# A change to a kernel

A Trainium2 kernel in Tile for eight cores. Each change is traced through the code before it is run; then its result is given, and at the end why.

## The inputs

From the reference program:

~~~python
kernel_name = 'mk_adaln_d1_jaxref_r8_6d157e'
~~~

The reference program's inputs, by name, type and shape, before any split over the cores:

~~~text
L0_attn_x: bfloat16 [2, 1024, 128]
L0_attn_Wk: bfloat16 [128, 128]
L0_attn_Wq: bfloat16 [128, 128]
L0_attn_Wv: bfloat16 [128, 128]
L0_attn_Wo: bfloat16 [128, 128]
L0_attn_bo: bfloat16 [128]
L0_attn_kln_w: bfloat16 [8]
L0_attn_kln_b: bfloat16 [8]
L0_attn_qln_w: bfloat16 [8]
L0_attn_qln_b: bfloat16 [8]
L0_ffn_router_w: bfloat16 [128, 8]
L0_ffn_w1: bfloat16 [8, 128, 512]
L0_ffn_b1: bfloat16 [8, 512]
L0_ffn_w2: bfloat16 [8, 512, 128]
L0_ffn_b2: bfloat16 [8, 128]
L0_c: bfloat16 [2, 128]
L0_wmod: bfloat16 [128, 768]
~~~

## The kernel

This version passes the check below.

~~~python
import numpy as np
import ml_dtypes
import concourse.bass as bass
import concourse.tile as tile
from concourse import mybir
from concourse.kernels.custom_comms.mesh import tile_mesh_allgather_device
F32 = mybir.dt.float32
BF = mybir.dt.bfloat16
U32 = mybir.dt.uint32
ACT = mybir.ActivationFunctionType
OP = mybir.AluOpType
AX = mybir.AxisListType
ENG = mybir.EngineType
GROUPS = [list(range(8))]
P = 128
EPS = 1e-5
MAX_EXPERTS = ((0, 1, 2, 3), (1, 2))
MASKED = ((), (3, 4, 5, 6, 7))
def input_shard_spec():
    return {
        "L0_attn_x": ("core_a", None, None),
        "L0_c": ("core_a", None),
    }
def _const_table():
    p = np.arange(P)
    ident = np.eye(P)
    cen = ident - (p[:, None] // 8 == p[None, :] // 8) / 8.0
    blk8 = (p[:, None] // 8 == p[None, :] // 8) / 8.0
    strict = (p[:, None] < p[None, :]) * 1.0
    hm = (p[:, None] // 8 == np.arange(16)[None, :]) * 1.0
    io = np.broadcast_to(np.arange(8.0)[None, :], (P, 8))
    sel = np.array([[1.0 if q in s else 0.0 for s in MAX_EXPERTS] for q in p])
    return np.concatenate([ident, cen, blk8, strict, hm, io, sel], 1).astype(ml_dtypes.bfloat16)
def _core_table():
    out = np.zeros((8, P, P + 24 + 32))
    k = np.arange(P)
    m = np.arange(32)
    for pid in range(8):
        b, j = pid // 4, pid % 4
        out[pid, :, :P] = np.tile(np.where(k[None, :] <= 4 * m[:, None] + j, 0.0, -1.0e30), (4, 1))
        out[pid, :, P + 24 :] = np.where(k[:, None] <= 4 * m[None, :] + j, 3.0e38, 0.0)
        for r in range(8):
            rb, rj = r // 4, r % 4
            out[pid, :, P + r] = rb == b
            out[pid, :, P + 8 + r] = rb == b and rj <= j
            out[pid, :, P + 16 + r] = rb < b
    return out.astype(ml_dtypes.bfloat16)
def kernel(tc: tile.TileContext, ins: dict, outs: list) -> None:
    nc = tc.nc
    x = ins["L0_attn_x"]
    out = outs[0]
    pid = nc.partition_id()
    j = pid % 4
    ctab = nc.inline_tensor(_const_table(), name="ctab")
    ptab = nc.inline_tensor(_core_table(), name="ptab")
    with (
        tc.tile_pool(name="cst", bufs=1) as cst,
        tc.tile_pool(name="wk", bufs=2) as wk,
        tc.tile_pool(name="pp", bufs=4) as pp,
        tc.tile_pool(name="sc", bufs=2, space=bass.MemoryType.PSUM) as scp,
        tc.tile_pool(name="nd", bufs=1, space=bass.MemoryType.PSUM) as ndp,
        tc.tile_pool(name="mm", bufs=3, space=bass.MemoryType.PSUM) as mmp,
    ):
        xa = cst.tile([P, 8, P], BF, name="xa")
        x3 = x[0].rearrange("(k p) d -> p k d", p=P)
        cT = cst.tile([P, 1], BF, name="cT")
        ct = cst.tile([P, 4 * P + 26], BF, name="ct")
        wmod = cst.tile([P, 6 * P], BF, name="wmod")
        wkq = cst.tile([P, 2, P], BF, name="wkq")
        wv = cst.tile([P, P], BF, name="wv")
        nc.sync.dma_start(xa[:, 0:2, :], x3[:, 0:2, :])
        nc.scalar.dma_start(xa[:, 2:4, :], x3[:, 2:4, :])
        nc.scalar.dma_start(cT[:], ins["L0_c"][:, :].rearrange("a d -> d a"))
        nc.sync.dma_start(ct[:], ctab[:, :])
        nc.sync.dma_start(wmod[:, 0 : 2 * P], ins["L0_wmod"][:, 0 : 2 * P])
        nc.sync.dma_start(wkq[:, 0, :], ins["L0_attn_Wk"][:, :])
        nc.sync.dma_start(wkq[:, 1, :], ins["L0_attn_Wq"][:, :])
        nc.sync.dma_start(xa[:, 4:8, :], x3[:, 4:8, :])
        nc.sync.dma_start(wv[:], ins["L0_attn_Wv"][:, :])
        nc.sync.dma_start(wmod[:, 2 * P : 6 * P], ins["L0_wmod"][:, 2 * P : 6 * P])
        ident = ct[:, 0:P]
        cen = ct[:, P : 2 * P]
        blk8 = ct[:, 2 * P : 3 * P]
        strict = ct[:, 3 * P : 4 * P]
        hmask = ct[:, 4 * P : 4 * P + 16]
        eidx = ct[:, 4 * P + 16 : 4 * P + 24]
        esel = ct[:, 4 * P + 24 : 4 * P + 26]
        lnw = cst.tile([P, 4], BF, name="lnw")
        for i, n in enumerate(["L0_attn_kln_w", "L0_attn_qln_w", "L0_attn_qln_b"]):
            src = ins[n][:]
            nc.gpsimd.dma_start(
                lnw[:, i : i + 1],
                bass.AP(tensor=src.tensor, offset=src.offset, ap=[[0, 16], [1, 8], [1, 1]]),
            )
        pt = cst.tile([P, P + 56], BF, name="pt")
        nc.sync.dma_start(pt[:], ptab[bass.ds(pid, 1), :, :].rearrange("a p f -> (a p) f"))
        cmask = pt[:, 0:P]
        cap = pt[:, P + 24 : P + 56]
        wo = cst.tile([P, P], BF, name="wo")
        nc.sync.dma_start(wo[:], ins["L0_attn_Wo"][:, :])
        bo = cst.tile([P, P], BF, name="bo")
        nc.sync.dma_start(bo[:], ins["L0_attn_bo"][:].partition_broadcast(P))
        xq = cst.tile([P, 2, P], BF, name="xq")
        nc.sync.dma_start(
            xq[:].unsqueeze(2),
            x[0].rearrange("(q p j) d -> p q j d", q=2, j=4)[:, :, bass.ds(j, 1), :],
        )
        rw = cst.tile([P, 8], BF, name="rw")
        nc.sync.dma_start(rw[:], ins["L0_ffn_router_w"][:, :])
        b1n = cst.tile([P, 512], BF, name="b1n")
        nc.gpsimd.memset(b1n[:], 0.0)
        nc.sync.dma_start(b1n[0:8, :], ins["L0_ffn_b1"][:, :])
        b2t = cst.tile([P, P], BF, name="b2t")
        nc.gpsimd.memset(b2t[:], 0.0)
        nc.sync.dma_start(b2t[0:8, :], ins["L0_ffn_b2"][:, :])
        w1 = cst.tile([P, 8, 512], BF, name="w1")
        w2 = cst.tile([P, 8, 4, P], BF, name="w2")
        for e in range(0, 8, 2):
            nc.sync.dma_start(w1[:, e : e + 2, :], ins["L0_ffn_w1"][e : e + 2].rearrange("e d f -> d e f"))
            nc.sync.dma_start(
                w2[:, e : e + 2], ins["L0_ffn_w2"][e : e + 2].rearrange("e (p t) d -> p e t d", t=4)
            )
        w1v = w1[:].rearrange("p e (f t) -> p e t f", t=4)
        order = tc.manual_schedule(engines={ENG.PE, ENG.Activation, ENG.DVE, ENG.Pool})
        order.__enter__()
        nc.scalar.preload_act_table_set("natural_log_exp_and_others")
        wz = cst.tile([P, P], BF, name="wz")
        nc.vector.memset(wz[:], 0.0)
        def warm(k):
            wp = mmp.tile([P, P], F32, tag="mm", name="wp")
            for _ in range(4 * k):
                nc.tensor.matmul(wp[:], wz[:], wz[:], start=True, stop=True)
        epsc = cst.tile([P, 1], F32, name="epsc")
        nc.vector.memset(epsc[:], EPS)
        nhalf = cst.tile([P, 1], F32, name="nhalf")
        nc.vector.memset(nhalf[:], -0.5)
        c01 = cst.tile([P, 2, 2], F32, name="c01")
        nc.vector.memset(c01[:, :, 0:1], 0.0)
        nc.vector.memset(c01[:, :, 1:2], 1.0)
        vx = cst.tile([P, 8, 16, 9], BF, name="vx")
        nc.vector.memset(vx[:, :, :, 8:9], 1.0)
        pbd = cst.tile([P, 3, 2, 8, P], BF, name="pbd")
        for i in range(3):
            nc.vector.memset(pbd[:, i, :, :, 0 : 32 * (i + 1)], 0.0)
        ones = cst.tile([P, P], BF, name="ones")
        nc.gpsimd.memset(ones[:], 1.0)
        hmx = cst.tile([P, 16, P], BF, name="hmx")
        def head_masks(hh):
            nc.gpsimd.tensor_copy(
                hmx[:, 8 * hh : 8 * hh + 8], hmask[:, 8 * hh : 8 * hh + 8].unsqueeze(2).to_broadcast([P, 8, P])
            )
        head_masks(0)
        qsc = cst.tile([P, 2], F32, name="qsc")
        kws = wk.tile([P, 1], F32, name="kws")
        nc.gpsimd.tensor_scalar(kws[:], lnw[:, 0:1], 8.0 ** -0.5, None, OP.mult)
        nc.gpsimd.tensor_tensor(qsc[:], lnw[:, 1:3], kws[:].to_broadcast([P, 2]), OP.mult)
        kone = cst.tile([P, 1], F32, name="kone")
        bnd = wk.tile([P, 2], F32, name="bnd")
        bt = cst.tile([P, 1], BF, name="bt")
        flag = cst.tile([P, 1], mybir.dt.int32, name="flag")
        nc.gpsimd.tensor_tensor(bnd[:], qsc[:], qsc[:], OP.mult)
        nc.gpsimd.tensor_scalar(bnd[:, 0:1], bnd[:, 0:1], 8.0, None, OP.mult)
        nc.gpsimd.tensor_tensor(bt[:], bnd[:, 0:1], bnd[:, 1:2], OP.add)
        shq = cst.tile([P, 2, P], F32, name="shq")
        nc.gpsimd.memset(kone[:], 0.0)
        nc.gpsimd.tensor_copy(
            shq[:].rearrange("p a b -> p (a b)"), qsc[:, 1:2].to_broadcast([P, 2 * P])
        )
        head_masks(1)
        es = cst.tile([P, 2], F32, name="es")
        idf = cst.tile([P, P], F32, name="idf")
        nc.gpsimd.tensor_copy(es[:], esel)
        nc.gpsimd.tensor_copy(idf[:], ident)
        st = wk.tile([P, 8, 6], F32, name="st")
        mv = wk.tile([P, 8, 2], F32, name="mv")
        rs = wk.tile([P, 8], F32, name="rs")
        xn = cst.tile([P, 8, P], BF, name="xn")
        hT = cst.tile([P, 8, P], BF, name="hT")
        def ln_stats(hf):
            for kt in range(4 * hf, 4 * hf + 4):
                nc.vector.bn_stats(st[:, kt, :], xa[:, kt, :])
            for kt in range(4 * hf, 4 * hf + 4):
                nc.vector.bn_aggr(mv[:, kt, :], st[:, kt, :])
        def ln_rs(hf):
            ks = slice(4 * hf, 4 * hf + 4)
            nc.scalar.activation(rs[:, ks], mv[:, ks, 1], ACT.Ln, bias=epsc[:])
            nc.scalar.activation(rs[:, ks], rs[:, ks], ACT.Exp, scale=-0.5)
        def ln_xn(eng, kt):
            eng.tensor_scalar(
                xn[:, kt, :], xa[:, kt, :], mv[:, kt, 0:1], rs[:, kt : kt + 1], OP.subtract, OP.mult
            )
        def ln_tp(kt, tp):
            nc.tensor.transpose(tp[:, kt % 4, :], xn[:, kt, :], ident)
        def ln_h(k0, k1, tp):
            nc.vector.tensor_scalar(
                hT[:, k0:k1, :], tp[:, k0 % 4 : k0 % 4 + k1 - k0, :], mc[:, 1:2], mc[:, 0:1], OP.mult, OP.add
            )
        se = wk.tile([P, 1], F32, name="se")
        sil = cst.tile([P, 1], BF, name="sil")
        mc = cst.tile([P, 4], F32, name="mc")
        def modulation(g):
            modc = mmp.tile([P, 2], F32, tag="mm", name="modc")
            for n in range(2):
                i = 3 * g + n
                nc.tensor.matmul(modc[:, n : n + 1], wmod[:, i * P : (i + 1) * P], sil[:], start=True, stop=True)
            nc.vector.tensor_tensor(mc[:, 2 * g : 2 * g + 2], modc[:], c01[:, 0, :], OP.add)
        gg = cst.tile([P, 2, P], F32, name="gg")
        wog = cst.tile([P, P], BF, name="wog")
        xqg = cst.tile([P, 2, P], F32, name="xqg")
        silb = cst.tile([P, P], BF, name="silb")
        grow = []
        def gates_mm():
            grow.append(mmp.tile([P, 2, P], F32, tag="mm", name="modr"))
            for g in range(2):
                nc.tensor.matmul(
                    grow[0][:, g, :], silb[:], wmod[:, (2 + 3 * g) * P : (3 + 3 * g) * P], start=True, stop=True
                )
        def gates():
            h = wk.tile([P, 2, P], F32, name="h")
            ab = wk.tile([P, 2, P], F32, name="ab")
            nc.vector.tensor_scalar(h[:], grow[0][:], 0.0, 0.5, OP.is_ge, OP.subtract)
            nc.vector.scalar_tensor_tensor(ab[:], h[:], 4.0, grow[0][:], OP.mult, OP.mult)
            nc.vector.scalar_tensor_tensor(gg[:], ab[:], 0.5, h[:], OP.max, OP.mult)
            nc.gpsimd.tensor_tensor(wog[:], wo[:], gg[:, 0, :], OP.mult)
            bog = wk.tile([P, P], F32, name="bog")
            nc.gpsimd.tensor_tensor(bog[:], bo[:], gg[:, 0, :], OP.mult)
            for qt in range(2):
                nc.gpsimd.tensor_tensor(xqg[:, qt, :], xq[:, qt, :], bog[:], OP.add)
        wT = cst.tile([P, 2, P], BF, name="wT")
        wc = cst.tile([P, 2, P], BF, name="wc")
        kT = cst.tile([P, 8, P], BF, name="kT")
        qp = cst.tile([P, 2, P], BF, name="qp")
        qm = cst.tile([P, 2, 16, P], BF, name="qm")
        hTj = hT[:].rearrange("p k (m j) -> p k m j", j=4)
        wq = cst.tile([P, 224], BF, name="wq")
        nc.vector.memset(wq[:], 0.0)
        def idle(k):
            for _ in range(k):
                nc.tensor.matmul(ndt[:, 288:512], wz[:], wq[:], start=False, stop=False, skip_group_check=True)
        class KProj:
            def __init__(self, k0, k1, pool, tag):
                self.k0, self.k1, self.n = k0, k1, (k1 - k0) * P
                self.pool, self.tag = pool, tag
            def mm(self):
                self.pt = self.pool.tile([P, 2, self.n], F32, tag=self.tag, name="kps")
                self.ps, self.vs = self.pt[:, 0, :], self.pt[:, 1, :]
                nc.tensor.matmul(
                    self.ps[:],
                    wc[:, 0, :],
                    hT[:, self.k0 : self.k1, :].rearrange("p a b -> p (a b)"),
                    start=True,
                    stop=True,
                )
            def sq(self):
                self.sqt = wk.tile([P, self.n], BF, tag="sq", name="sq", bufs=3)
                nc.scalar.activation(self.sqt[:], self.ps[:], ACT.Square)
            def var(self):
                nc.tensor.matmul(self.vs[:], blk8, self.sqt[:], start=True, stop=True)
            def ln(self):
                self.rk = wk.tile([P, self.n], F32, tag="rk", name="rk", bufs=3)
                nc.scalar.activation(self.rk[:], self.vs[:], ACT.Ln, bias=epsc[:])
            def exp(self):
                nc.scalar.activation(self.rk[:], self.rk[:], ACT.Exp, scale=-0.5)
            def mul(self):
                nc.vector.tensor_tensor(
                    kT[:, self.k0 : self.k1, :].rearrange("p a b -> p (a b)"), self.ps[:], self.rk[:], OP.mult
                )
            def plus(self):
                kk = kT[:, self.k0 : self.k1, :]
                nc.vector.tensor_scalar(kk, kk, kone[:], None, OP.add)
        class QProj(KProj):
            def __init__(self, qt):
                KProj.__init__(self, 0, 1, mmp, "mm")
                self.qt = qt
            def mm(self):
                self.pt = mmp.tile([P, 2, P], F32, tag="mm", name="qps")
                self.ps, self.vs = self.pt[:, 0, :], self.pt[:, 1, :]
                nc.tensor.matmul(
                    self.ps[:].rearrange("p (a b c) -> p a b c", b=32, c=1),
                    wc[:, 1, :],
                    hTj[:, 4 * self.qt : 4 * self.qt + 4, :, bass.ds(j, 1)],
                    start=True,
                    stop=True,
                )
            def mul(self):
                self.qh = wk.tile([P, P], F32, name="qh")
                nc.vector.tensor_tensor(self.qh[:], self.ps[:], self.rk[:], OP.mult)
            def aff(self):
                nc.vector.scalar_tensor_tensor(
                    qp[:, self.qt, :], self.qh[:], qsc[:, 0:1], shq[:, self.qt, :], OP.mult, OP.add
                )
        def mask_q(qt, h0, h1, eng=nc.vector):
            eng.tensor_tensor(
                qm[:, qt, h0:h1, :],
                qp[:, qt, :].unsqueeze(1).to_broadcast([P, h1 - h0, P]),
                hmx[:, h0:h1, :],
                OP.mult,
            )
        class VProj:
            def __init__(self, hf):
                self.hf = hf
            def mm(self):
                pool, tag = (scp, "sc") if self.hf == 0 else (mmp, "mm")
                self.ps = pool.tile([P, 4, P], F32, tag=tag, name="vps")
                for kt in range(4):
                    nc.tensor.matmul(self.ps[:, kt, :], hT[:, 4 * self.hf + kt, :], wv[:], start=True, stop=True)
            def ev(self, act):
                k = 4 * self.hf
                o = vx[:, k : k + 4, :, 0:8].rearrange("p k h i -> p (k h) i")
                i = self.ps[:].rearrange("p k (h i) -> p (k h) i", i=8)
                if act:
                    nc.scalar.activation(o, i, ACT.Copy)
                else:
                    nc.vector.tensor_copy(o, i)
        ndt = ndp.tile([P, 512], F32, name="nd")
        nd = ndt[:, 0 : 2 * 16 * 9].rearrange("p (q h i) -> p q h i", q=2, h=16)
        units = [(0, hh, kt) for hh in range(2) for kt in range(4)]
        units += [(1, 0, kt) for kt in (0, 1, 4, 2, 5, 3, 6, 7)]
        units += [(1, 1, kt) for kt in (0, 7, 1, 6, 2, 5, 4, 3)]
        spt = {}
        ppt = {}
        def scores(u, c):
            qt, hh, kt = units[u]
            m0 = max(0, 32 * (kt - 4 * qt))
            if u == 0:
                spt[u, c] = mmp.tile([P, 4, P], F32, tag="mm", name="s0")[:]
            elif c == 0:
                s = scp.tile([P, 8, P], F32, tag="sc", name="s")
                spt[u, 0], spt[u, 1] = s[:, 0:4], s[:, 4:8]
                spt[u] = s
            nc.tensor.matmul(
                spt[u, c][:, :, m0:P],
                kT[:, kt, :],
                qm[:, qt, 8 * hh + 4 * c : 8 * hh + 4 * c + 4, m0:P],
                start=True,
                stop=True,
                skip_group_check=True,
            )
        def expo(u):
            qt, hh, kt = units[u]
            i = kt - 4 * qt
            m0 = max(0, 32 * i)
            if i <= 0:
                pb = pp.tile([P, 8, P], BF, tag="pb", name="pb")[:]
            else:
                pb = pbd[:, i - 1, hh]
            if u == 0:
                for c in range(2):
                    nc.scalar.activation(pb[:, 4 * c : 4 * c + 4, :], spt[u, c], ACT.Exp)
            else:
                nc.scalar.activation(pb[:, :, m0:P], spt.pop(u)[:, :, m0:P], ACT.Exp)
            ppt[u] = pb
        def causal(u):
            qt, hh, kt = units[u]
            if kt >= 4 * qt:
                m0 = 32 * (kt - 4 * qt)
                pb = ppt[u][:, :, m0 : m0 + 32]
                nc.vector.tensor_tensor(pb, pb, cap.unsqueeze(1).to_broadcast([P, 8, 32]), OP.min)
        def av(u):
            qt, hh, kt = units[u]
            pb = ppt.pop(u)
            for h in range(8):
                nc.tensor.matmul(
                    nd[:, qt, 8 * hh + h, :],
                    pb[:, h, :],
                    vx[:, kt, 8 * hh + h, :],
                    start=h == 0 and (u == 0 or units[u - 1][0] < qt),
                    stop=h == 7 and (u + 1 == len(units) or units[u + 1][0] > qt),
                    skip_group_check=True,
                )
        x1 = cst.tile([P, 2, P], F32, name="x1")
        h2T = cst.tile([P, 2, P], BF, name="h2T")
        em32 = cst.tile([P, 2, 8], F32, name="em32")
        emp = cst.tile([P, 2, P], BF, name="emp")
        nc.gpsimd.memset(emp[:], 0.0)
        gk = cst.tile([P, 2], F32, name="gk")
        acc = cst.tile([P, 2, P], F32, name="acc")
        class Post:
            def __init__(self, qt):
                self.qt = qt
            def norm(self):
                rd = wk.tile([P, 16], F32, name="rd")
                nc.vector.reciprocal(rd[:], nd[:, self.qt, :, 8])
                self.o = wk.tile([P, 16, 8], BF, name="o")
                nc.vector.tensor_tensor(
                    self.o[:], nd[:, self.qt, :, 0:8], rd[:].unsqueeze(2).to_broadcast([P, 16, 8]), OP.mult
                )
            def tr(self):
                otp = mmp.tile([P, P], BF, tag="mm", name="otp")
                nc.tensor.transpose(otp[:], self.o[:].rearrange("p h i -> p (h i)"), ident)
                self.oT = wk.tile([P, P], BF, name="oT")
                nc.vector.tensor_copy(self.oT[:], otp[:])
            def wo(self):
                op = mmp.tile([P, P], F32, tag="mm", name="op")
                nc.tensor.matmul(op[:], self.oT[:], wog[:], start=True, stop=True)
                xr = x1[:, self.qt, :]
                nc.vector.tensor_tensor(xr, op[:], xqg[:, self.qt, :], OP.add)
                s2 = wk.tile([P, 6], F32, name="s2")
                self.m2 = wk.tile([P, 2], F32, name="m2")
                nc.vector.bn_stats(s2[:], xr)
                nc.vector.bn_aggr(self.m2[:], s2[:])
            def ln(self):
                self.r2 = wk.tile([P, 1], F32, name="r2")
                if self.qt == 0:
                    nc.gpsimd.tensor_scalar(self.r2[:], self.m2[:, 1:2], EPS, None, OP.add)
                    nc.gpsimd.tensor_tensor(self.r2[:], self.r2[:], nhalf[:], OP.pow)
                else:
                    nc.scalar.activation(self.r2[:], self.m2[:, 1:2], ACT.Ln, bias=epsc[:])
                    nc.scalar.activation(self.r2[:], self.r2[:], ACT.Exp, scale=-0.5)
            def hn(self):
                self.h = wk.tile([P, P], BF, name="hn")
                nc.vector.tensor_scalar(
                    self.h[:], x1[:, self.qt, :], self.m2[:, 0:1], self.r2[:], OP.subtract, OP.mult
                )
            def tr2(self):
                tp = mmp.tile([P, P], BF, tag="mm", name="tp2")
                nc.tensor.transpose(tp[:], self.h[:], ident)
                nc.vector.tensor_scalar(h2T[:, self.qt, :], tp[:], mc[:, 3:4], mc[:, 2:3], OP.mult, OP.add)
        class Route:
            def __init__(self, qt):
                self.qt = qt
            def mm(self):
                self.lg = mmp.tile([P, 8], F32, tag="mm", name="lg")
                nc.tensor.matmul(self.lg[:], h2T[:, self.qt, :], rw[:], start=True, stop=True)
            def pick(self):
                qt = self.qt
                self.mx = wk.tile([P, 8], F32, name="mx")
                nc.vector.max(self.mx[:], self.lg[:])
                ix = wk.tile([P, 8], U32, name="ix")
                nc.vector.max_index(ix[:], self.mx[:], self.lg[:])
                ixf = wk.tile([P, 1], F32, name="ixf")
                nc.vector.tensor_copy(ixf[:], ix[:, 0:1])
                nc.vector.tensor_scalar(emp[:, qt, 0:8], eidx, ixf[:], None, OP.is_equal)
                nc.gpsimd.tensor_copy(em32[:, qt, :], emp[:, qt, 0:8])
                self.nmx = wk.tile([P, 1], F32, name="nmx")
                nc.gpsimd.tensor_scalar(self.nmx[:], self.mx[:, 0:1], -1.0, None, OP.mult)
            def gate(self):
                ex = wk.tile([P, 8], F32, name="ex")
                sm = wk.tile([P, 1], F32, name="sm")
                nc.scalar.activation(ex[:], self.lg[:], ACT.Exp, bias=self.nmx[:], accum_out=sm[:])
                nc.vector.reciprocal(gk[:, self.qt : self.qt + 1], sm[:])
            def bias(self):
                etp = mmp.tile([P, P], BF, tag="mm", name="etp")
                nc.tensor.transpose(etp[:], emp[:, self.qt, :], ident)
                self.eT = wk.tile([P, P], BF, name="eT")
                nc.vector.tensor_copy(self.eT[:], etp[:])
            def bias2(self):
                yb = mmp.tile([P, P], F32, tag="mm", name="yb")
                nc.tensor.matmul(yb[:], self.eT[:], cb[:, self.qt, :], start=True, stop=True)
                nc.scalar.activation(acc[:, self.qt, :], yb[:], ACT.Copy)
        rk_in = cst.tile([P, 8, P], BF, name="rk_in")
        rk_row = cst.tile([P, 8, P], BF, name="rk_row")
        rk_all = cst.tile([P, 8, P], BF, name="rk_all")
        def rank_weights():
            def bc(k):
                return pt[:, P + 8 * k : P + 8 * k + 8].unsqueeze(2).to_broadcast([P, 8, P])
            on, ii = (t.unsqueeze(1).to_broadcast([P, 8, P]) for t in (strict, ident))
            nc.gpsimd.tensor_tensor(rk_in[:], on, bc(0), OP.mult)
            nc.gpsimd.tensor_tensor(rk_all[:], ii, bc(1), OP.mult)
            nc.gpsimd.tensor_tensor(rk_in[:], rk_in[:], rk_all[:], OP.add)
            nc.gpsimd.tensor_copy(rk_row[:], bc(0))
            nc.gpsimd.tensor_copy(rk_all[:], bc(2))
        b1t = cst.tile([P, 8, 4], BF, name="b1t")
        b1f = cst.tile([P, 8, 4], F32, name="b1f")
        nb1 = cst.tile([P, 8, 4], F32, name="nb1")
        cb = cst.tile([P, 2, P], BF, name="cb")
        bsb = cst.tile([P, P], F32, name="bsb")
        nc.gpsimd.memset(bsb[:], 0.0)
        big = cst.tile([P, 8, 512], BF, name="big")
        bigv = big[:].rearrange("p e (f t) -> p e t f", t=4)
        far = cst.tile([P, 8], F32, name="far")
        def bias_rows():
            nc.gpsimd.tensor_scalar(far[:], ident[:, 0:8], 1.0, 1.0e30, OP.subtract, OP.mult)
            for e in MASKED[1]:
                nc.gpsimd.tensor_scalar(big[:, e, :], b1n[:], idf[:, e : e + 1], far[:, e : e + 1], OP.mult, OP.add)
        def bias_in():
            btp0 = mmp.tile([P, 4, P], BF, tag="mm", name="btp0")
            for t in range(4):
                nc.tensor.transpose(btp0[:, t, :], b1n[:].rearrange("e (f t) -> e t f", t=4)[:, t, :], ident)
            nc.vector.tensor_copy(b1t[:].rearrange("p e t -> p t e"), btp0[:, :, 0:8])
            nc.gpsimd.tensor_scalar(nb1[:], b1t[:], -1.0, None, OP.mult)
            nc.gpsimd.tensor_copy(b1f[:], b1t[:])
        def bias_mid(k):
            bps = mmp.tile([P, 2], F32, tag="mm", name="bps")
            for e in (2 * k, 2 * k + 1):
                for f in range(4):
                    nc.tensor.matmul(
                        bps[:, e % 2 : e % 2 + 1], w2[:, e, f, :], b1t[:, e, f : f + 1], start=f == 0, stop=f == 3
                    )
            nc.vector.tensor_copy(bsb[:, 2 * k : 2 * k + 2], bps[:])
        def bias_out():
            btp = mmp.tile([P, P], F32, tag="mm", name="btp")
            nc.tensor.transpose(btp[:], bsb[:], idf[:])
            for qt in range(2):
                nc.vector.scalar_tensor_tensor(cb[:, qt, :], btp[:], es[:, qt : qt + 1], b2t[:], OP.mult, OP.add)
        hps, yps, hpp, pair, ysum = {}, {}, {}, [], []
        def moe_up(qt, e):
            masked = e in MASKED[qt]
            if qt == 1:
                if e % 2 == 0:
                    pair.append(scp.tile([P, 8, P], F32, tag="sc", name="hp"))
                hp = pair[-1][:, 4 * (e % 2) : 4 * (e % 2) + 4, :]
            elif e < 5:
                hp = mmp.tile([P, 4, P], F32, tag="mm", name="hp")[:]
            else:
                hp = scp.tile([P, 4, P], F32, tag="sc", name="hp")[:]
            h1 = wk.tile([P, 4, P], BF, name="h1", bufs=6)
            for f in range(4):
                nc.tensor.matmul(
                    hp[:, f, :],
                    w1v[:, e, f, :],
                    h2T[:, qt, :],
                    start=f == 0,
                    stop=not masked and f == 3,
                    skip_group_check=True,
                )
            hpp[qt, e] = hp, h1
        def moe_mask(e):
            hp = hpp[1, e][0]
            for f in range(4):
                nc.tensor.matmul(
                    hp[:, f, :], bigv[:, e, f, :], r1.eT[:], start=False, stop=f == 3, skip_group_check=True
                )
        def moe_relu(qt, e, eng, fs=range(4)):
            hp, h1 = hpp[qt, e]
            if e in MASKED[qt]:
                if eng is nc.scalar:
                    nc.scalar.activation(h1[:], hp, ACT.Relu)
                else:
                    nc.vector.tensor_scalar(h1[:], hp, 0.0, None, OP.max)
            elif e not in MAX_EXPERTS[qt]:
                for f in fs:
                    nc.scalar.activation(h1[:, f, :], hp[:, f, :], ACT.Relu, bias=b1f[:, e, f : f + 1])
            else:
                nc.vector.tensor_tensor(h1[:], hp, nb1[:, e, :].unsqueeze(2).to_broadcast([P, 4, P]), OP.max)
            hps[qt, e] = h1
        def moe_down(qt, e):
            h1 = hps.pop((qt, e))
            yp = mmp.tile([P, P], F32, tag="mm", name="yp")
            for f in range(4):
                nc.tensor.matmul(yp[:], h1[:, f, :], w2[:, e, f, :], start=f == 0, stop=f == 3)
            yps[qt, e] = yp
        def moe_sum(e):
            h1 = hps.pop((1, e))
            if not ysum:
                ysum.append(mmp.tile([P, P], F32, tag="mm", name="ysum"))
            for f in range(4):
                nc.tensor.matmul(
                    ysum[0][:], h1[:, f, :], w2[:, e, f, :], start=(e, f) == (MASKED[1][0], 0), stop=(e, f) == (MASKED[1][-1], 3)
                )
        def moe_acc(qt, e):
            nc.vector.scalar_tensor_tensor(
                acc[:, qt, :], yps.pop((qt, e))[:], em32[:, qt, e : e + 1], acc[:, qt, :], OP.mult, OP.add
            )
        def shift_scores():
            va = wk.tile([P, 4], F32, name="va")
            nc.vector.tensor_scalar(va[:], mv[:, 4:8, 1], EPS, None, OP.add)
            nc.gpsimd.tensor_tensor(rs[:, 4:8], va[:], nhalf[:].to_broadcast([P, 4]), OP.pow)
            t4 = ndt[:].rearrange("p (a b) -> p a b", b=P)
            for kt in range(4, 8):
                ln_xn(nc.vector, kt)
                nc.tensor.matmul(t4[:, kt % 4, :], xn[:, kt, :], ident, start=True, stop=True)
            ln_h(4, 8, t4)
            def normed(w, rhs, n, o):
                t = ndt[:, 0 : 2 * n].rearrange("p (a b) -> p a b", b=n)
                a = wk.tile([P, n], F32, tag="nra", name="nra")
                b = wk.tile([P, n], BF, tag="nrb", name="nrb")
                v = wk.tile([P, n], F32, tag="nrv", name="nrv")
                ps = t[:, 0, :]
                nc.tensor.matmul(
                    ps if n == 2 * P else ps.rearrange("p (a b c) -> p a b c", b=32, c=1), w, rhs, start=True, stop=True
                )
                nc.vector.tensor_copy(a[:], ps)
                nc.vector.tensor_tensor(b[:], a[:], a[:], OP.mult)
                nc.tensor.matmul(t[:, 1, :], blk8, b[:], start=True, stop=True)
                nc.vector.tensor_scalar(v[:], t[:, 1, :], EPS, None, OP.add)
                nc.gpsimd.tensor_tensor(v[:], v[:], nhalf[:].to_broadcast([P, n]), OP.pow)
                nc.vector.tensor_tensor(o, a[:], v[:], OP.mult)
            for k in range(0, 8, 2):
                kr = slice(k, k + 2)
                normed(
                    wc[:, 0, :],
                    hT[:, kr, :].rearrange("p a b -> p (a b)"),
                    2 * P,
                    kT[:, kr, :].rearrange("p a b -> p (a b)"),
                )
            mtab = wk.tile([P, 4, P], BF, name="mtab")
            nid = wk.tile([P, P], BF, name="nid")
            nc.vector.memset(mtab[:], 0.0)
            for i in range(4):
                r = slice(32 * i, 32 * i + 32)
                if i:
                    nc.vector.memset(mtab[0 : 32 * i, i, :], -1.0e30)
                nc.vector.tensor_copy(mtab[r, i, :], cmask[r, :])
            nc.vector.tensor_scalar(nid[:], ident, -0.125, None, OP.mult)
            for qt in range(2):
                qn = wk.tile([P, P], F32, name="qn")
                normed(wc[:, 1, :], hTj[:, 4 * qt : 4 * qt + 4, :, bass.ds(j, 1)], P, qn[:])
                nc.vector.tensor_scalar(qp[:, qt, :], qn[:], qsc[:, 0:1], qsc[:, 1:2], OP.mult, OP.add)
                mask_q(qt, 0, 16)
                mx = wk.tile([P, 2, 16], F32, name="mxs")
                for h in range(16):
                    for c in range(qt + 1):
                        nc.tensor.matmul(
                            t4, qm[:, qt, h, :], kT[:, 4 * c : 4 * c + 4, :], start=True, stop=c < qt
                        )
                        if c == qt:
                            nc.tensor.matmul(t4, ident, mtab[:], start=False, stop=True)
                        nc.vector.tensor_reduce(
                            mx[:, c, h : h + 1], ndt[:], AX.X, OP.max
                        )
                if qt:
                    nc.vector.tensor_tensor(mx[:, 0, :], mx[:, 0, :], mx[:, 1, :], OP.max)
                mxx = wk.tile([P, 16, 8], BF, name="mxx")
                nc.vector.tensor_copy(mxx[:], mx[:, 0, :].unsqueeze(2).to_broadcast([P, 16, 8]))
                t = ndt[:, 0:P]
                nc.tensor.matmul(t, cen, qp[:, qt, :], start=True, stop=False)
                nc.tensor.matmul(t, mxx[:].rearrange("p h i -> p (h i)"), nid[:], start=False, stop=True)
                nc.vector.tensor_tensor(qn[:], t, qp[:, qt, :], OP.subtract)
                nc.vector.tensor_tensor(shq[:, qt, :], shq[:, qt, :], qn[:], OP.add)
            nc.vector.memset(kone[:], 1.0)
        q0, q1 = QProj(0), QProj(1)
        ka, kb = KProj(0, 2, mmp, "mm"), KProj(2, 4, scp, "sc")
        kc, kd = KProj(4, 6, mmp, "mm"), KProj(6, 8, mmp, "mm")
        v0, v1 = VProj(0), VProj(1)
        warm(8)
        nc.scalar.activation(se[:], cT[:], ACT.Exp, scale=-1.0)
        ln_stats(0)
        ln_rs(0)
        nc.vector.tensor_scalar(se[:], se[:], 1.0, None, OP.add)
        nc.vector.reciprocal(se[:], se[:])
        nc.vector.tensor_tensor(sil[:], se[:], cT[:], OP.mult)
        ln_xn(nc.vector, 0)
        modulation(0)
        wtp = scp.tile([P, 2, P], BF, tag="sc", name="wtp")
        for a in range(2):
            nc.tensor.transpose(wtp[:, a, :], wkq[:, a, :], ident)
        nc.scalar.activation(wT[:], wtp[:], ACT.Copy)
        tpa = mmp.tile([P, 4, P], BF, tag="mm", name="tpa")
        tpb = mmp.tile([P, 4, P], BF, tag="mm", name="tpb")
        warm(1)
        ln_tp(0, tpa)
        ln_xn(nc.vector, 1)
        ln_tp(1, tpa)
        ln_xn(nc.vector, 2)
        wcp = scp.tile([P, 2, P], F32, tag="sc", name="wcp")
        for a in range(2):
            nc.tensor.matmul(wcp[:, a, :], wT[:, a, :], cen, start=True, stop=True)
        nc.scalar.activation(wc[:], wcp[:], ACT.Copy)
        ln_tp(2, tpb)
        ln_h(0, 2, tpa)
        ln_xn(nc.vector, 3)
        warm(1)
        ln_tp(3, tpb)
        ln_h(2, 4, tpb)
        warm(1)
        bps_ = mmp.tile([P, 1], F32, tag="mm", name="bps_")
        nc.tensor.matmul(bps_[:], blk8, bt[:], start=True, stop=True)
        nc.vector.tensor_scalar(flag[:], bps_[:], 27.0, None, OP.is_ge)
        ka.mm()
        q0.mm()
        kb.mm()
        v0.mm()
        ka.sq()
        q0.sq()
        ka.var()
        q0.var()
        for kt in range(4, 8):
            nc.vector.bn_stats(st[:, kt, :], xa[:, kt, :])
        v0.ev(False)
        for kt in range(4, 8):
            nc.vector.bn_aggr(mv[:, kt, :], st[:, kt, :])
        fv = nc.values_load(flag[0:1, 0:1], engines=[ENG.PE, ENG.DVE, ENG.Pool])
        with tc.If(fv > 0):
            shift_scores()
        warm(4)
        q0.ln()
        ka.ln()
        q0.exp()
        ka.exp()
        nc.scalar.activation(rs[:, 4:8], mv[:, 4:8, 1], ACT.Ln, bias=epsc[:])
        kb.sq()
        nc.scalar.activation(rs[:, 4:8], rs[:, 4:8], ACT.Exp, scale=-0.5)
        kb.var()
        warm(2)
        q0.mul()
        q0.aff()
        ka.mul()
        mask_q(0, 0, 4)
        ka.plus()
        mask_q(0, 4, 8)
        ln_xn(nc.vector, 4)
        ln_xn(nc.vector, 5)
        mask_q(0, 8, 16, nc.gpsimd)
        kb.ln()
        kb.exp()
        scores(0, 0)
        scores(0, 1)
        kb.mul()
        kb.plus()
        ln_xn(nc.vector, 6)
        ln_xn(nc.vector, 7)
        scores(1, 0)
        scores(1, 1)
        tp1 = mmp.tile([P, 4, P], BF, tag="mm", name="tp1")
        ln_tp(4, tp1)
        ln_tp(5, tp1)
        def tp_rest():
            ln_tp(6, tp1)
            ln_tp(7, tp1)
            ln_h(4, 8, tp1)
        p0, p1, r0, r1 = Post(0), Post(1), Route(0), Route(1)
        todo = {
            1: [tp_rest],
            2: [q1.mm, kc.mm, kd.mm],
            3: [q1.sq, kc.sq],
            4: [q1.var, kc.var, kd.sq],
            5: [q1.ln, kc.ln, q1.exp, kc.exp, q1.mul, q1.aff, lambda: mask_q(1, 0, 8), kc.mul, kc.plus, kd.var,
                lambda: mask_q(1, 8, 16, nc.gpsimd)],
            6: [kd.ln, kd.exp, kd.mul, v1.mm],
            7: [kd.plus, lambda: v1.ev(False), lambda: nc.vector.tensor_copy(silb[:], sil[:].to_broadcast([P, P]))],
            8: [gates_mm, lambda: modulation(1), gates, bias_in],
            9: [p0.norm, lambda: bias_mid(0)],
            10: [p0.tr, lambda: bias_mid(1), lambda: bias_mid(2)],
            11: [p0.wo, p0.ln, lambda: bias_mid(3)],
            12: [p0.hn],
            13: [p0.tr2, bias_out],
            14: [r0.mm, r0.pick],
            16: [r0.bias],
            17: [r0.gate],
            18: [r0.bias2, bias_rows, rank_weights],
        }
        up = lambda e: [lambda: moe_up(0, e), lambda: moe_relu(0, e, nc.vector)]
        dn = lambda e: [lambda: moe_down(0, e), lambda: moe_acc(0, e)]
        for u, fs in {
            14: up(0), 17: up(1), 18: dn(0), 19: up(2), 20: dn(1), 22: dn(2) + up(3),
        }.items():
            todo.setdefault(u, []).extend(fs)
        n = len(units)
        IDLE = [0, 0, 1, 1, 2, 2] + [0] * 16
        for u in range(n):
            if u >= 1 and u + 1 < n:
                scores(u + 1, 0)
                scores(u + 1, 1)
            expo(u)
            if u >= 1:
                causal(u - 1)
            for v in [v for v in sorted(ppt) if v < u - (units[v][2] >= 4 * units[v][0])]:
                av(v)
            for f in todo.get(u, []):
                f()
            if 2 <= u:
                idle(IDLE[u - 2])
        moe_up(0, 4)
        for v in sorted(ppt)[:-1]:
            av(v)
        causal(n - 1)
        av(n - 1)
        moe_relu(0, 4, nc.scalar)
        p1.norm()
        moe_up(0, 5)
        moe_down(0, 3)
        p1.tr()
        moe_up(0, 6)
        moe_relu(0, 5, nc.scalar)
        p1.wo()
        moe_relu(0, 6, nc.scalar, (0, 1))
        p1.ln()
        moe_relu(0, 6, nc.scalar, (2, 3))
        moe_acc(0, 3)
        moe_down(0, 4)
        moe_acc(0, 4)
        moe_up(0, 7)
        moe_relu(0, 7, nc.scalar)
        moe_down(0, 5)
        p1.hn()
        p1.tr2()
        moe_acc(0, 5)
        r1.mm()
        moe_up(1, 0)
        moe_up(1, 1)
        moe_down(0, 6)
        r1.pick()
        moe_up(1, 2)
        moe_up(1, 3)
        moe_acc(0, 6)
        r1.gate()
        moe_relu(1, 0, nc.scalar)
        eall = cst.tile([P, 8, 2, 8], BF, name="eall")
        tile_mesh_allgather_device(tc, eall[:], emp[:, :, 0:8], "R p q e -> S p R q e", replica_groups=GROUPS)
        yq = cst.tile([P, 2, P], BF, name="yq")
        yall = cst.tile([P, 2, 8, P], BF, name="yall")
        ov = out.rearrange("b (q p j) d -> q p b (j d)", q=2, j=4)
        ranks = []
        g2 = wk.tile([P, 2], F32, name="g2")
        def rank_mm():
            pps = mmp.tile([P, 2, 8], F32, tag="mm", name="pps")
            ranks.append(pps)
            mm = [(pps[:], rk_in[:, r, :], eall[:, r]) for r in range(8)]
            mm += [
                (pps[:], rk_all[:, r, :], eall[:, r, i : i + 1, :].to_broadcast([P, 2, 8]))
                for r in range(4)
                for i in range(2)
            ]
            mm += [(pps[:, 1, :], rk_row[:, r, :], eall[:, r, 0, :]) for r in range(8)]
            for i, (o, w, v) in enumerate(mm):
                nc.tensor.matmul(o, w, v, start=i == 0, stop=i == len(mm) - 1, skip_group_check=True)
        def keep(q):
            pj = wk.tile([P, 8], F32, name="pj")
            pos = wk.tile([P, 1], F32, name="pos")
            nc.vector.scalar_tensor_tensor(
                pj[:], ranks[0][:, q, :], 1.0, em32[:, q, :], OP.mult, OP.mult, accum_out=pos[:]
            )
            nc.vector.tensor_scalar(g2[:, q : q + 1], pos[:], 256.5, gk[:, q : q + 1], OP.is_le, OP.mult)
        def base1():
            yt = wk.tile([P, P], F32, name="yt")
            nc.gpsimd.tensor_scalar(yt[:], acc[:, 1, :], g2[:, 1:2], None, OP.mult)
            nc.gpsimd.tensor_tensor(yt[:], yt[:], gg[:, 1, :], OP.mult)
            nc.gpsimd.tensor_tensor(x1[:, 1, :], yt[:], x1[:, 1, :], OP.add)
        def finish(q):
            yt = wk.tile([P, P], F32, name="yt")
            if q == 0:
                nc.gpsimd.tensor_scalar(yt[:], acc[:, q, :], g2[:, q : q + 1], None, OP.mult)
                nc.gpsimd.tensor_tensor(yt[:], yt[:], gg[:, 1, :], OP.mult)
                nc.gpsimd.tensor_tensor(yq[:, q, :], yt[:], x1[:, q, :], OP.add)
            else:
                nc.vector.scalar_tensor_tensor(yt[:], ysum[0][:], g2[:, q : q + 1], gg[:, 1, :], OP.mult, OP.mult)
                nc.vector.tensor_tensor(yq[:, q, :], yt[:], x1[:, q, :], OP.add)
            tile_mesh_allgather_device(tc, yall[:, q], yq[:, q, :], "R p f -> S p R f", replica_groups=GROUPS)
            nc.sync.dma_start(ov[q], yall[:, q].rearrange("p (b j) d -> p b (j d)", b=2))
        moe_down(0, 7)
        r1.bias()
        moe_acc(0, 7)
        moe_mask(3)
        moe_relu(1, 1, nc.vector)
        moe_relu(1, 2, nc.vector)
        moe_relu(1, 3, nc.scalar)
        moe_down(1, 0)
        moe_up(1, 4)
        moe_up(1, 5)
        moe_mask(4)
        moe_mask(5)
        r1.bias2()
        moe_acc(1, 0)
        moe_relu(1, 4, nc.scalar)
        moe_relu(1, 5, nc.vector)
        moe_down(1, 1)
        moe_acc(1, 1)
        moe_down(1, 2)
        moe_acc(1, 2)
        moe_up(1, 6)
        moe_up(1, 7)
        moe_mask(6)
        moe_mask(7)
        moe_relu(1, 6, nc.scalar)
        moe_relu(1, 7, nc.vector)
        rank_mm()
        moe_sum(3)
        moe_sum(4)
        moe_sum(5)
        moe_sum(6)
        moe_sum(7)
        keep(0)
        keep(1)
        finish(0)
        base1()
        finish(1)
        order.__exit__(None, None, None)
~~~

## The check

Each version is built for the chip and then run in the instruction-level simulator with its race detector on. The run must end, and the outputs must be finite and agree with the reference within bounds. A version can fail by a data race, a semaphore race, a deadlock, NaN or inf, wrong values, a read of memory that it has not written, or a refusal by the build. The simulator fills memory that was never written with NaN and refuses most reads of bytes that still belong to an earlier tile. Tile gives a tile its slot at its first write; tiles of one tag take their slots in the order in which the code first writes them, while other ready work may be reordered; a deadlock over slots is found when the kernel is built.

## Change 1, to the kernel above

~~~diff
--- before.py
+++ after.py
@@ -56,7 +56,7 @@
     with (
         tc.tile_pool(name="cst", bufs=1) as cst,
         tc.tile_pool(name="wk", bufs=2) as wk,
-        tc.tile_pool(name="pp", bufs=4) as pp,
+        tc.tile_pool(name="pp", bufs=6) as pp,
         tc.tile_pool(name="sc", bufs=2, space=bass.MemoryType.PSUM) as scp,
         tc.tile_pool(name="nd", bufs=1, space=bass.MemoryType.PSUM) as ndp,
         tc.tile_pool(name="mm", bufs=3, space=bass.MemoryType.PSUM) as mmp,
@@ -316,7 +316,7 @@
         nd = ndt[:, 0 : 2 * 16 * 9].rearrange("p (q h i) -> p q h i", q=2, h=16)
         units = [(0, hh, kt) for hh in range(2) for kt in range(4)]
         units += [(1, 0, kt) for kt in (0, 1, 4, 2, 5, 3, 6, 7)]
-        units += [(1, 1, kt) for kt in (0, 7, 1, 6, 2, 5, 4, 3)]
+        units += [(1, 1, kt) for kt in (0, 7, 1, 6, 4, 5, 2, 3)]
         spt = {}
         ppt = {}
         def scores(u, c):
@@ -540,18 +540,21 @@
             for f in range(4):
                 nc.tensor.matmul(yp[:], h1[:, f, :], w2[:, e, f, :], start=f == 0, stop=f == 3)
             yps[qt, e] = yp
+        def sum_bias():
+            ysum.append(mmp.tile([P, P], F32, tag="mm", name="ysum"))
+            nc.tensor.matmul(ysum[0][:], r1.eT[:], cb[:, 1, :], start=True, stop=False)
         def moe_sum(e):
             h1 = hps.pop((1, e))
-            if not ysum:
-                ysum.append(mmp.tile([P, P], F32, tag="mm", name="ysum"))
             for f in range(4):
                 nc.tensor.matmul(
-                    ysum[0][:], h1[:, f, :], w2[:, e, f, :], start=(e, f) == (MASKED[1][0], 0), stop=(e, f) == (MASKED[1][-1], 3)
+                    ysum[0][:], h1[:, f, :], w2[:, e, f, :], start=False, stop=(e, f) == (MASKED[1][-1], 3)
                 )
         def moe_acc(qt, e):
-            nc.vector.scalar_tensor_tensor(
-                acc[:, qt, :], yps.pop((qt, e))[:], em32[:, qt, e : e + 1], acc[:, qt, :], OP.mult, OP.add
-            )
+            yp, a, g = yps.pop((qt, e))[:], acc[:, qt, :], em32[:, qt, e : e + 1]
+            if (qt, e) == (1, 0):
+                nc.vector.tensor_scalar(a, yp, g, None, OP.mult)
+            else:
+                nc.vector.scalar_tensor_tensor(a, yp, g, a, OP.mult, OP.add)
         def shift_scores():
             va = wk.tile([P, 4], F32, name="va")
             nc.vector.tensor_scalar(va[:], mv[:, 4:8, 1], EPS, None, OP.add)
@@ -691,6 +694,8 @@
         mask_q(0, 4, 8)
         ln_xn(nc.vector, 4)
         ln_xn(nc.vector, 5)
+        ln_xn(nc.gpsimd, 6)
+        ln_xn(nc.gpsimd, 7)
         mask_q(0, 8, 16, nc.gpsimd)
         kb.ln()
         kb.exp()
@@ -698,8 +703,6 @@
         scores(0, 1)
         kb.mul()
         kb.plus()
-        ln_xn(nc.vector, 6)
-        ln_xn(nc.vector, 7)
         scores(1, 0)
         scores(1, 1)
         tp1 = mmp.tile([P, 4, P], BF, tag="mm", name="tp1")
@@ -713,31 +716,30 @@
         todo = {
             1: [tp_rest],
             2: [q1.mm, kc.mm, kd.mm],
-            3: [q1.sq, kc.sq],
-            4: [q1.var, kc.var, kd.sq],
-            5: [q1.ln, kc.ln, q1.exp, kc.exp, q1.mul, q1.aff, lambda: mask_q(1, 0, 8), kc.mul, kc.plus, kd.var,
-                lambda: mask_q(1, 8, 16, nc.gpsimd)],
-            6: [kd.ln, kd.exp, kd.mul, v1.mm],
-            7: [kd.plus, lambda: v1.ev(False), lambda: nc.vector.tensor_copy(silb[:], sil[:].to_broadcast([P, P]))],
-            8: [gates_mm, lambda: modulation(1), gates, bias_in],
-            9: [p0.norm, lambda: bias_mid(0)],
-            10: [p0.tr, lambda: bias_mid(1), lambda: bias_mid(2)],
-            11: [p0.wo, p0.ln, lambda: bias_mid(3)],
-            12: [p0.hn],
-            13: [p0.tr2, bias_out],
-            14: [r0.mm, r0.pick],
-            16: [r0.bias],
-            17: [r0.gate],
-            18: [r0.bias2, bias_rows, rank_weights],
+            3: [q1.sq, kc.sq, q1.var, kc.var],
+            4: [q1.ln, q1.exp, kc.ln, kc.exp, kd.sq, q1.mul, q1.aff, lambda: mask_q(1, 0, 8), kc.mul, kc.plus,
+                kd.var, lambda: mask_q(1, 8, 16, nc.gpsimd)],
+            5: [kd.ln, kd.exp, kd.mul, kd.plus, v1.mm],
+            6: [lambda: v1.ev(False), lambda: nc.vector.tensor_copy(silb[:], sil[:].to_broadcast([P, P]))],
+            7: [gates_mm, lambda: modulation(1)],
+            8: [gates, bias_in],
+            10: [p0.norm, lambda: bias_mid(0), lambda: bias_mid(1)],
+            11: [p0.tr, lambda: bias_mid(2), lambda: bias_mid(3)],
+            12: [p0.wo, p0.ln],
+            13: [p0.hn, bias_out],
+            14: [p0.tr2],
+            15: [r0.mm, r0.pick],
+            17: [r0.bias],
+            18: [r0.gate],
+            19: [r0.bias2, bias_rows, rank_weights],
         }
         up = lambda e: [lambda: moe_up(0, e), lambda: moe_relu(0, e, nc.vector)]
         dn = lambda e: [lambda: moe_down(0, e), lambda: moe_acc(0, e)]
-        for u, fs in {
-            14: up(0), 17: up(1), 18: dn(0), 19: up(2), 20: dn(1), 22: dn(2) + up(3),
-        }.items():
+        for u, fs in {16: up(0), 18: up(1), 19: dn(0), 20: up(2), 21: dn(1), 22: up(3) + dn(2)}.items():
             todo.setdefault(u, []).extend(fs)
         n = len(units)
-        IDLE = [0, 0, 1, 1, 2, 2] + [0] * 16
+        IDLE = [0, 1, 1, 2, 2, 2] + [0] * 16
+        LAG = 2
         for u in range(n):
             if u >= 1 and u + 1 < n:
                 scores(u + 1, 0)
@@ -745,7 +747,7 @@
             expo(u)
             if u >= 1:
                 causal(u - 1)
-            for v in [v for v in sorted(ppt) if v < u - (units[v][2] >= 4 * units[v][0])]:
+            for v in [v for v in sorted(ppt) if v < u - LAG * (units[v][2] >= 4 * units[v][0])]:
                 av(v)
             for f in todo.get(u, []):
                 f()
@@ -779,13 +781,14 @@
         r1.mm()
         moe_up(1, 0)
         moe_up(1, 1)
+        r1.pick()
         moe_down(0, 6)
-        r1.pick()
         moe_up(1, 2)
         moe_up(1, 3)
         moe_acc(0, 6)
+        moe_relu(1, 0, nc.scalar)
         r1.gate()
-        moe_relu(1, 0, nc.scalar)
+        r1.bias()
         eall = cst.tile([P, 8, 2, 8], BF, name="eall")
         tile_mesh_allgather_device(tc, eall[:], emp[:, :, 0:8], "R p q e -> S p R q e", replica_groups=GROUPS)
         yq = cst.tile([P, 2, P], BF, name="yq")
@@ -814,36 +817,29 @@
             nc.vector.tensor_scalar(g2[:, q : q + 1], pos[:], 256.5, gk[:, q : q + 1], OP.is_le, OP.mult)
         def base1():
             yt = wk.tile([P, P], F32, name="yt")
-            nc.gpsimd.tensor_scalar(yt[:], acc[:, 1, :], g2[:, 1:2], None, OP.mult)
-            nc.gpsimd.tensor_tensor(yt[:], yt[:], gg[:, 1, :], OP.mult)
-            nc.gpsimd.tensor_tensor(x1[:, 1, :], yt[:], x1[:, 1, :], OP.add)
+            nc.vector.scalar_tensor_tensor(yt[:], acc[:, 1, :], g2[:, 1:2], gg[:, 1, :], OP.mult, OP.mult)
+            nc.vector.tensor_tensor(x1[:, 1, :], yt[:], x1[:, 1, :], OP.add)
         def finish(q):
             yt = wk.tile([P, P], F32, name="yt")
-            if q == 0:
-                nc.gpsimd.tensor_scalar(yt[:], acc[:, q, :], g2[:, q : q + 1], None, OP.mult)
-                nc.gpsimd.tensor_tensor(yt[:], yt[:], gg[:, 1, :], OP.mult)
-                nc.gpsimd.tensor_tensor(yq[:, q, :], yt[:], x1[:, q, :], OP.add)
-            else:
-                nc.vector.scalar_tensor_tensor(yt[:], ysum[0][:], g2[:, q : q + 1], gg[:, 1, :], OP.mult, OP.mult)
-                nc.vector.tensor_tensor(yq[:, q, :], yt[:], x1[:, q, :], OP.add)
+            a = acc[:, 0, :] if q == 0 else ysum[0][:]
+            nc.vector.scalar_tensor_tensor(yt[:], a, g2[:, q : q + 1], gg[:, 1, :], OP.mult, OP.mult)
+            nc.vector.tensor_tensor(yq[:, q, :], yt[:], x1[:, q, :], OP.add)
             tile_mesh_allgather_device(tc, yall[:, q], yq[:, q, :], "R p f -> S p R f", replica_groups=GROUPS)
             nc.sync.dma_start(ov[q], yall[:, q].rearrange("p (b j) d -> p b (j d)", b=2))
-        moe_down(0, 7)
-        r1.bias()
-        moe_acc(0, 7)
-        moe_mask(3)
         moe_relu(1, 1, nc.vector)
         moe_relu(1, 2, nc.vector)
+        moe_down(0, 7)
+        moe_mask(3)
         moe_relu(1, 3, nc.scalar)
+        moe_acc(0, 7)
         moe_down(1, 0)
         moe_up(1, 4)
         moe_up(1, 5)
         moe_mask(4)
         moe_mask(5)
-        r1.bias2()
         moe_acc(1, 0)
         moe_relu(1, 4, nc.scalar)
-        moe_relu(1, 5, nc.vector)
+        moe_relu(1, 5, nc.scalar)
         moe_down(1, 1)
         moe_acc(1, 1)
         moe_down(1, 2)
@@ -853,9 +849,10 @@
         moe_mask(6)
         moe_mask(7)
         moe_relu(1, 6, nc.scalar)
-        moe_relu(1, 7, nc.vector)
+        moe_relu(1, 7, nc.scalar)
+        sum_bias()
+        moe_sum(3)
         rank_mm()
-        moe_sum(3)
         moe_sum(4)
         moe_sum(5)
         moe_sum(6)
~~~

### Trace

1. The diff in order.
   - `pp` gets 6 buffers (tag "pb").
   - The last eight units become kt 0,7,1,6,4,5,2,3.
   - `sum_bias` opens `ysum` with the `cb` product. `moe_sum` no longer sets start. `moe_acc(1,0)` initialises `acc[:,1]`.
   - `ln_xn` 6 and 7 go to Pool.
   - The `todo` table is shifted (tag "mm", 3 banks), and `IDLE` changes.
   - `LAG = 2` replaces a one-unit delay in the choice of `av`, which accumulates in the single `ndt` bank.
   - The tail is reordered: `r1.pick`, `r1.bias`, relus, downs, `sum_bias`, `rank_mm`.
   - `base1` and `finish` move to VectorE.

2. `pp` growth is two more [128, 8, 128] bf16 slots, 4 KiB per partition. Tiles of `pbd` and `pb` are held longer under the lag. `pbd[:,2,1]` is written by `expo(7)` and again by `expo(17)`, while `av(7)` runs at u=10, so no reuse collides.

3. `ln_xn(nc.gpsimd, 6)` reads `xa`, `mv` and `rs[:,4:8]`, all SBUF, and writes `xn` in SBUF, so the rule that GpSimd cannot touch PSUM is met. The `rs` Exp precedes it in the code, and Tile adds the cross-engine wait. Closed.

4. Could the shifted `todo` table deadlock the three "mm" slots? The first writes from u=0 are s0, s0, tp1, then q1, kc, kd at u=2. `v1.mm` at u=5 takes q1's slot after `q1.mul` at u=4. At u=7 `grow` takes kc's and `modc` takes kd's, whose last read is `kd.mul` at u=5. btp0 takes v1's at u=8.
   - At u=10 two bps tiles take the slots of `grow` and `modc`, both read by u=8. otp at u=11 takes btp0's, and the next bps pair takes those of the first two.
   - op at u=12 takes otp's, btp takes bps2's, tp2 bps3's, lg op's, hp0 btp's, etp tp2's.
   - From u=18 on come hp1, yb, yp0, hp2, yp1, hp3, yp2 and hp4; `r0.gate`, the last reader of lg, comes just before hp1 in the code, and each of the others also follows the last readers of the earlier "mm" tiles.
   - Every slot's last reader stands earlier in the code than its next writer. No cycle.

5. The tail slots: yp3 takes hp3's, otp yp2's, op hp4's; yp4, yp5, tp2, lg, yp6 and etp each find a slot whose last reader stands earlier in the code. `moe_down(0,7)` comes after `r1.gate`, the last reader of lg; before (1,0), (1,1), (1,2) and `ysum` every earlier "mm" tile has been read, the `moe_acc` calls all precede, and pps needs only a slot beside that of `ysum`. The "sc" pair for experts 4 and 5 waits for relus (1,0) and (1,1), both earlier. Closed.

6. `ysum` now starts with `r1.eT` times `cb[:,1,:]`, start=True, over the full [128,128] output. `cb` comes from `bias_out` at u=13 and `r1.eT` from the moved `r1.bias`. The later `moe_sum` matmuls add with start=False. `acc[:,1]` is first written by `moe_acc(1,0)` before (1,1) and (1,2) read it. Both moves close.

7. VectorE in `finish(1)` reads one PSUM tensor, `ysum`, and SBUF operands otherwise, within the one-PSUM-input limit.

8. Idle matmuls: `IDLE[1]` is 1, so at u=3 one matmul with start=False writes `ndt[:,288:512]`. Is a first_mm ahead of it? `av(0)` is diagonal, needs 0 < u-2, hence u=3, and `av` precedes `idle` in the loop body. The bits of the bank are already cleared, so the idle product of zeros overwrites. Closed.

9. Does the lag preserve the order of `av` in that bank? The choice is `v < u - LAG * (units[v][2] >= 4 * units[v][0])`. Units 0 to 7 have qt=0 and kt 0..3, so all are diagonal: `av(v)` runs at u=v+3. Unit 8 is (1,0,0), and 0 >= 4 is false, so it runs at u=9.
   - u=3: av(0). u=8: av(5).
   - u=9: 6 < 7 holds, 7 < 7 fails, 8 < 9 holds. The list is [6, 8].
   - u=10: 7 < 8 holds, 9 < 10 holds. The list is [7, 9].
   Thus `av(8)` precedes `av(7)` on the PE. With the old delay of one, 7 < 9-1 held at u=9 and the list was [7, 8].

10. The flag is `start=h == 0 and (u == 0 or units[u - 1][0] < qt)`. For unit 8, `units[7][0]` is 0 < 1, so h=0 sets start. `nd` for both qt lies in `ndt`, 288 of 512 fp32 columns of one bank. The Trainium skill's PSUM page states that first_mm clears the written-bits over the whole 2 KiB bank on the quadrants written, here all 128 partitions, leaving data alone. The code itself depends on this: `av(0)` sets start for head 0 only, and the other heads' columns must then overwrite.

11. `av(7)`, (0,1,3), follows with start False, since `units[6][0]` is 0, not below 0. Its columns are `nd[:,0,8..15,:]`, whose bits were just cleared. The matmul without first_mm therefore overwrites the sums of units 4, 5 and 6 instead of adding. `skip_group_check=True` leaves no group check to object, and PE order makes this the same on every run.

12. What values remain? Unit 7 has i=3, so `pb = pbd[:, 2, 1]`, and `nc.vector.memset(pbd[:, i, :, :, 0 : 32 * (i + 1)], 0.0)` leaves columns 0..95 at zero; `expo` writes 96..127 only. The columns are queries, which become the output partitions. On partitions 0..95, heads 8..15, numerator and denominator column 8 are exactly 0.

13. `p0.norm` at u=10 follows `av(7)`. `reciprocal(rd, nd[:,0,:,8])` gives 1/0 = inf, and `nd[...] * rd` gives 0 × inf = NaN in `o`. The transpose and the Wo matmul spread it into `x1[:,0,:]`, hence `yq` and the output.

14. Weighing: slots, Pool operands, `ysum` start and idle matmuls close. The overtaking of `av(7)` by `av(8)` is certain on every schedule, and the zeroed denominators make the first visible symptom a non-finite value rather than a merely wrong one. The forecast is inf and NaN at `p0.norm`.

Verdict before the run: it produces NaN or inf (chance of passing: 3 in 100).

### Result

The version produced NaN or inf.

~~~text
concourse.bass_interp.WorkerFailure: Worker process crashed during simulation: 1 (exit code 1), 2 (exit code 1), 3 (exit code 1), 4 (exit code 1), 5 (exit code 1), 6 (exit code 1), 7 (exit code 1), 8 (exit code 1)
Worker 1 raised bass_rust.NonfiniteError: rd_873 has 6144 nonfinite elements, 37.5%
(The other workers' errors are in this exception's `raised`, and on stderr.)
~~~

## Trying a fix

Steps 9 to 13 found this fault. The message's `rd_873` is the `rd` of `p0.norm`: 96 of 128 partitions times 8 of 16 heads is 37.5%. That is 768 elements per core; 6144 is eight times that, since the multiply reads `rd` through `to_broadcast([P, 16, 8])`.

~~~diff
--- before.py
+++ after.py
@@ -748,5 +748,5 @@
             if u >= 1:
                 causal(u - 1)
-            for v in [v for v in sorted(ppt) if v < u - LAG * (units[v][2] >= 4 * units[v][0])]:
+            for v in [v for v in sorted(ppt) if v < u - LAG * (units[v][2] >= 4 * units[v][0]) + (v == 7)]:
                 av(v)
             for f in todo.get(u, []):
~~~

Unit 7 alone gets a lag of one. At u=9 the tests 6 < 7, 7 < 8 and 8 < 9 hold, so the list is [6, 7, 8] and unit 8's start comes after every qt=0 sum. `causal(7)` ran at u=8, before `av(7)`. No tile is held longer, so slots stay as traced, and `p0.norm` at u=10 reads unchanged data. The main risk is a second fault in the reordered tail, hidden so far; its slots and starts recount cleanly. Chance of passing: 88 in 100.

The patched version passed the check.

The run confirms that issuing `av(7)` ahead of `av(8)` is enough for the check; the patched version was not run on a chip. The patch cures the fault and gives up one unit of delay, for unit 7 only; `LAG = 2` stays for the other diagonal units. The term `(v == 7)` is tied to this unit list and this lag. Holding `av(8)` back until u=10, behind `av(7)`, is another place to mend.

## Why change 1 failed

The deciding rule is on the Trainium skill's PSUM page: a matmul with start clears the written-bits of the whole bank on the quadrants it writes, so the next matmul without start of a group still open there overwrites its sums instead of adding. Before the change the one-unit delay gave [7, 8] at u=9, which kept that start last.

On a chip the sums would be lost too: the page measured the clearing on trn2, and matmuls complete in program order. The chip was not run.

The trace in hindsight. The right cause was reached. Step 9 decided it by writing out the lists for u=9 and u=10; steps 10 to 12 carried it through the bank-wide clear to the zero denominators, and these steps hold. The simulator stopped at `rd`, so the NaN in `o` of step 13 was not reached. The patched version changes only the choice of `av` and passes, so the slots, the Pool `ln_xn`, the `ysum` start and the idle matmuls of steps 2 to 8 pass the check as well. The trace named no second fault.

To carry over. When a change delays some accumulating matmuls and not others, list the issue order around each group boundary by hand, and check that no other group's start in the same PSUM bank and quadrants falls between the first and the last matmul of a group.
